# Row-maximum transposes widened to all 128 columns, and the attention-output transpose issued one step earlier from another PSUM bank

A Trainium2 kernel in raw Bass, reviewed for correctness before it was run.

## The reference

~~~python
import numpy as np
import jax
import jax.numpy as jnp
def _softmax(x, axis=-1):
    return jax.nn.softmax(x, axis=axis)
def _gelu(x):
    return jax.nn.gelu(x, approximate=True)
def _silu(x):
    return jax.nn.silu(x)
def _sigmoid(x):
    return jax.nn.sigmoid(x)
def _layernorm(x, axis=-1, eps=1e-05):
    m = jnp.mean(x, axis=axis, keepdims=True)
    v = jnp.var(x, axis=axis, keepdims=True)
    return (x - m) / jnp.sqrt(v + eps)
def _scatter_add(tgt, idx, src, axis=0):
    return tgt.at[idx].add(src)
def _segment_sum(src, seg, n):
    return jax.ops.segment_sum(src, seg, n)
kernel_name = 'mk_xattn_ffn_d1_seqx_r8_ae4e09'
def setup_inputs(seed: int=0):
    np.random.seed(seed)
    _w = jnp.asarray
    def _rec_inputs():
        import jax
        import jax.numpy as jnp
        _rk = jax.random.key(seed)
        x = 7.22e-05 + 1 * jax.random.normal(jax.random.fold_in(_rk, 1), (8, 128, 128), jnp.float32)
        _lenS = 128 - jax.random.randint(jax.random.fold_in(_rk, 7), (8,), 0, max(1, 128 // 4) + 1, jnp.int32)
        _lenS2 = 128 - jax.random.randint(jax.random.fold_in(_rk, 8), (8,), 0, max(1, 128 // 4) + 1, jnp.int32)
        _ctx_1024P = jax.random.normal(jax.random.fold_in(_rk, 11), (8, 16, 128), jnp.float32)
        _ctx_1024c = jax.random.dirichlet(jax.random.fold_in(_rk, 511), 0.3 * jnp.ones((16,), jnp.float32), (8, 128))
        _ctx_1024t = jnp.einsum('bsk,bkd->bsd', _ctx_1024c, _ctx_1024P)
        _ctx_1024t = _ctx_1024t * jax.lax.rsqrt(jnp.mean(jnp.square(_ctx_1024t)) + 1e-12) * 0.953939
        ctx_1024 = 4.13588e-05 + 0.999923 * (_ctx_1024t + 0.3 * jax.random.normal(jax.random.fold_in(_rk, 611), (8, 128, 128), jnp.float32))
        return (x, ctx_1024)
    x, ctx_1024 = _rec_inputs()
    def _L0_xattn_setup():
        import jax, jax.numpy as jnp
        import numpy as np
        N_HEAD = 16
        D_MODEL = 128
        D_K = D_MODEL // N_HEAD
        key = jax.random.key(seed)
        ks = jax.random.split(key, 11)
        B, S = (4, 256)
        s = 1.0 / np.sqrt(D_MODEL)
        return {'q': jax.random.normal(ks[0], (B, S, D_MODEL), jnp.float32), 'k': jax.random.normal(ks[1], (B, S, D_MODEL), jnp.float32), 'v': jax.random.normal(ks[2], (B, S, D_MODEL), jnp.float32), 'wq': jax.random.normal(ks[3], (D_MODEL, D_MODEL), jnp.float32) * s, 'bq': jax.random.normal(ks[4], (D_MODEL,), jnp.float32) * s, 'wk': jax.random.normal(ks[5], (D_MODEL, D_MODEL), jnp.float32) * s, 'bk': jax.random.normal(ks[6], (D_MODEL,), jnp.float32) * s, 'wv': jax.random.normal(ks[7], (D_MODEL, D_MODEL), jnp.float32) * s, 'bv': jax.random.normal(ks[8], (D_MODEL,), jnp.float32) * s, 'wo': jax.random.normal(ks[9], (D_MODEL, D_MODEL), jnp.float32) * s, 'bo': jax.random.normal(ks[10], (D_MODEL,), jnp.float32) * s}
    _L0_xattn_all = _L0_xattn_setup()
    _L0_xattn_in = {k: v for k, v in _L0_xattn_all.items() if k in ('wq', 'bq', 'wk', 'bk', 'wv', 'bv', 'wo', 'bo')}
    del _L0_xattn_all
    def _L0_ffn_setup():
        import jax, jax.numpy as jnp
        import numpy as np
        E = 32
        K = 4
        H = 128
        F = 128
        LIMIT = 7.0
        ALPHA = 1.702
        EPS = 1e-05
        def _rmsnorm(x, scale):
            t = x * jax.lax.rsqrt(jnp.mean(x * x, axis=-1, keepdims=True) + EPS)
            return t * scale
        def _swiglu(h):
            glu = jnp.minimum(h[..., ::2], LIMIT)
            lin = jnp.clip(h[..., 1::2], -LIMIT, LIMIT)
            return glu * jax.nn.sigmoid(ALPHA * glu) * (lin + 1.0)
        key = jax.random.key(seed)
        ks = jax.random.split(key, 8)
        B, S = (1, 128)
        x = jax.random.normal(ks[0], (B, S, H), dtype=jnp.float32)
        norm_scale = jnp.ones((H,), dtype=jnp.float32)
        gate_w = jax.random.normal(ks[1], (E, H), dtype=jnp.float32) * 0.02
        gate_b = jnp.zeros((E,), dtype=jnp.float32)
        w1 = jax.random.normal(ks[2], (E, 2 * F, H), dtype=jnp.float32) * 0.02
        b1 = jnp.zeros((E, 2 * F), dtype=jnp.float32)
        w2 = jax.random.normal(ks[3], (E, H, F), dtype=jnp.float32) * 0.02
        b2 = jnp.zeros((E, H), dtype=jnp.float32)
        return {'x': x, 'norm_scale': norm_scale, 'gate_w': gate_w, 'gate_b': gate_b, 'w1': w1, 'b1': b1, 'w2': w2, 'b2': b2}
    _L0_ffn_all = _L0_ffn_setup()
    _L0_ffn_in = {k: v for k, v in _L0_ffn_all.items() if k in ('norm_scale', 'gate_w', 'gate_b', 'w1', 'b1', 'w2', 'b2')}
    del _L0_ffn_all
    return {'x': x, 'ctx_1024': ctx_1024, 'L0_xattn_wq': _L0_xattn_in['wq'], 'L0_xattn_bq': _L0_xattn_in['bq'], 'L0_xattn_wk': _L0_xattn_in['wk'], 'L0_xattn_bk': _L0_xattn_in['bk'], 'L0_xattn_wv': _L0_xattn_in['wv'], 'L0_xattn_bv': _L0_xattn_in['bv'], 'L0_xattn_wo': _L0_xattn_in['wo'], 'L0_xattn_bo': _L0_xattn_in['bo'], 'L0_ffn_norm_scale': _L0_ffn_in['norm_scale'], 'L0_ffn_gate_w': _L0_ffn_in['gate_w'], 'L0_ffn_gate_b': _L0_ffn_in['gate_b'], 'L0_ffn_w1': _L0_ffn_in['w1'], 'L0_ffn_b1': _L0_ffn_in['b1'], 'L0_ffn_w2': _L0_ffn_in['w2'], 'L0_ffn_b2': _L0_ffn_in['b2']}
def reference(x, ctx_1024, L0_xattn_wq, L0_xattn_bq, L0_xattn_wk, L0_xattn_bk, L0_xattn_wv, L0_xattn_bv, L0_xattn_wo, L0_xattn_bo, L0_ffn_norm_scale, L0_ffn_gate_w, L0_ffn_gate_b, L0_ffn_w1, L0_ffn_b1, L0_ffn_w2, L0_ffn_b2):
    import jax
    import jax.numpy as jnp
    def _L0_xattn_ref(q, k, v, wq, bq, wk, bk, wv, bv, wo, bo):
        import jax, jax.numpy as jnp
        import numpy as np
        N_HEAD = 16
        D_MODEL = 128
        D_K = D_MODEL // N_HEAD
        B, S, _ = q.shape
        def proj(x, w, b):
            y = x @ w.T + b
            return y.reshape(B, -1, N_HEAD, D_K).transpose(0, 2, 1, 3)
        qh = proj(q, wq, bq)
        kh = proj(k, wk, bk)
        vh = proj(v, wv, bv)
        scale = jnp.sqrt(jnp.float32(D_K))
        scores = jnp.einsum('bhsd,bhtd->bhst', qh, kh) / scale
        attn = jax.nn.softmax(scores, axis=-1)
        out = jnp.einsum('bhst,bhtd->bhsd', attn, vh)
        out = out.transpose(0, 2, 1, 3).reshape(B, S, D_MODEL)
        return out @ wo.T + bo
    def _L0_ffn_ref(x, norm_scale, gate_w, gate_b, w1, b1, w2, b2):
        import jax, jax.numpy as jnp
        import numpy as np
        E = 32
        K = 4
        H = 128
        F = 128
        LIMIT = 7.0
        ALPHA = 1.702
        EPS = 1e-05
        def _rmsnorm(x, scale):
            t = x * jax.lax.rsqrt(jnp.mean(x * x, axis=-1, keepdims=True) + EPS)
            return t * scale
        def _swiglu(h):
            glu = jnp.minimum(h[..., ::2], LIMIT)
            lin = jnp.clip(h[..., 1::2], -LIMIT, LIMIT)
            return glu * jax.nn.sigmoid(ALPHA * glu) * (lin + 1.0)
        B, S, _ = x.shape
        t = _rmsnorm(x, norm_scale)
        g = t @ gate_w.T + gate_b
        tf = t.reshape(-1, H)
        gf = g.reshape(-1, E)
        T = tf.shape[0]
        vals, idx = jax.lax.top_k(gf, K)
        w = jax.nn.softmax(vals, axis=-1)
        combine = jnp.zeros((T, E), dtype=tf.dtype).at[jnp.arange(T)[:, None], idx].add(w)
        h1 = jnp.einsum('th,efh->tef', tf, w1) + b1
        h = _swiglu(h1)
        hw = h * combine[:, :, None]
        out = jnp.einsum('tef,ehf->th', hw, w2) + combine @ b2
        return x + out.reshape(B, S, H)
    x = x + _L0_xattn_ref(_layernorm(x, axis=-1), ctx_1024, ctx_1024, L0_xattn_wq, L0_xattn_bq, L0_xattn_wk, L0_xattn_bk, L0_xattn_wv, L0_xattn_bv, L0_xattn_wo, L0_xattn_bo)
    x = x + _L0_ffn_ref(_layernorm(x, axis=-1), L0_ffn_norm_scale, L0_ffn_gate_w, L0_ffn_gate_b, L0_ffn_w1, L0_ffn_b1, L0_ffn_w2, L0_ffn_b2)
    return x
_drawn_inputs = setup_inputs
def setup_inputs(seed=0):
    import zlib
    import numpy as np
    out = dict(_drawn_inputs(seed))
    spreads = {'L0_ffn_norm_scale': (1.0, 0.6),
     'L0_ffn_gate_b': (0.0, 0.46),
     'L0_ffn_b1': (0.0, 0.8),
     'L0_ffn_b2': (0.0, 0.336)}
    factors = {'L0_xattn_bq': 2.918, 'L0_xattn_bk': 8.0, 'L0_ffn_w1': 8.0, 'L0_ffn_w2': 7.645}
    for name, (base, spread) in spreads.items():
        noise = np.random.default_rng([zlib.crc32(name.encode()), seed]).standard_normal(out[name].shape)
        drawn = base * np.exp(spread * noise) if base else spread * noise
        out[name] = jnp.asarray(drawn.astype(out[name].dtype))
    for name, factor in factors.items():
        out[name] = (out[name] * factor).astype(out[name].dtype)
    return out
~~~

## The kernel before

This version passed the check below.

Parts that the change does not touch are left out, as marked.

~~~python
from contextlib import ExitStack
import numpy as np
import concourse.bass as bass
from concourse import mybir
F32 = mybir.dt.float32
BF16 = mybir.dt.bfloat16
I32 = mybir.dt.int32
U32 = mybir.dt.uint32
ALU = mybir.AluOpType
ACT = mybir.ActivationFunctionType
AX = mybir.AxisListType
P = 128
B = 8
D = 128
H = 16
DK = D // H
G = 4
HP = H // 2
E = 32
K = 4
FF = 128
TOK = B * P
C = 64
UNITS = 64
TILES = 48
PAIRS = TILES // 2
FIRST = E
SINGLES = E // 2
DOUBLE = UNITS - TILES
WB = 8
PE_ROWS = (1, 3, 5, 7)
U = 4
ITEMS = [(0,), (1,)] + [(2 * q, 2 * q + 1) for q in range(1, PAIRS)]
START = 3
BEFORE = [sum(map(len, ITEMS[:i])) for i in range(len(ITEMS) + 1)]
PARTS = ((0, 1), (1, 4), (4, 8))
ROW = D + 4
LIMIT = 7.0
ROUND = 3.0 * 2.0 ** 22
ALPHA = 1.702
EPS = 1e-5
C_ID, C_TRI, C_IOTA, C_BASE, C_CODE, C_P, C_DUMMY = 0, 128, 256, 288, 320, 352, 353
C_PAIR = C_DUMMY + TILES
C_NEXT, C_HALF, C_PART, C_MASK = C_PAIR + 1, C_PAIR + 2, C_PAIR + 3, C_PAIR + 4
C_BQ, C_BK, C_BV, C_END = C_MASK + 4, C_MASK + 8, C_MASK + 9, C_MASK + 11
C_BQF = C_MASK + 10
GH = H // G
SLOTS = 3
SUMMED = B - 3
def sent_back(i):
    return 16 * sum(len(ITEMS[j]) for j in range(i % U, i + 1, U))
def fetched(q):
    return 32 * (q // U + 1) - (16 if q % U == 0 else 0)
def shape_constants(bq, bk, bv):
    c = np.zeros((P, C_END), np.float32)
# ... lines 56 to 78 left out
def build(nc, x, ctxT, wqkvT, woT, bo, scale, gateT, gate_b, w12T, b12, blank, consts, out):
    ctx = ExitStack()
    def sb(name, shape, dt=F32):
        return ctx.enter_context(nc.sbuf_tensor(name, shape, dt))
    def sem(name):
        return ctx.enter_context(nc.semaphore(name))
    with ctx:
        routed = nc.dram_tensor("routed", (E * TOK, ROW), F32, kind="Internal").ap()
        returned = nc.dram_tensor("returned", (K * TOK + C * E + TILES * P, D), F32, kind="Internal").ap()
# ... lines 88 to 98 left out
        cst = sb("cst", [P, C_END])
        w12_sb = sb("w12_sb", [P, E, 2 * FF + D])
        wb = sb("wb", [P, WB, 2, 2 * FF + D])
        b_sb = sb("b_sb", [3 * E, 2 * FF + D])
        b_res = sb("b_res", [2 * E, 2, 2 * FF + D])
        bias_tab = sb("bias_tab", [P, 2 * FF + D], BF16)
        oh_first = sb("oh_first", [P, E], BF16)
        oh_unit = sb("oh_unit", [P, UNITS], BF16)
        tri_bf = sb("tri_bf", [P, P], BF16)
        sel = sb("sel", [P, GH, P], BF16)
        id_bf = sb("id_bf", [P, P], BF16)
        less_base = sb("less_base", [P, E], BF16)
        bo_full = sb("bo_full", [P, D])
        ones_bf = sb("ones_bf", [P, P], BF16)
        ones_f = sb("ones_f", [P, P])
        ident = cst[:, C_ID:C_ID + P]
        st1 = sb("st1", [P, B, 6])
        mv1 = sb("mv1", [P, B, 2])
        ve1 = sb("ve1", [P, B])
        rs1 = sb("rs1", [P, B])
        half_neg = sb("half_neg", [P, B])
        y_all = sb("y_all", [P, B, D])
        kT_sb = sb("kT_sb", [P, B, P])
        qm = sb("qm", [P, B, GH, P])
        diag_w = qm[:, 0:len(PE_ROWS), :, :]
        v_ext = sb("v_ext", [P, 2, H, 32])
        table_ahead = sb("table_ahead", [P, 1])
        mx = sb("mx", [P, G, 32], BF16)
        mx_words = mx[:, :, :].bitcast(F32)
        mx_parts = mx[:, :, :].rearrange("p g (c two) -> p g c two", two=2)
        mT_sb = sb("mT_sb", [P, P], BF16)
        pT = sb("pT", [P, 2, 2, HP // 2, P])
        oT = sb("oT", [P, G, P])
        rden = sb("rden", [P, H, 1])
        on = sb("on", [P, D])
        onT = sb("onT", [P, P])
        x2 = sb("x2", [P, B, D])
        st2 = sb("st2", [P, 6])
        mv2 = sb("mv2", [P, 2])
        ve2 = sb("ve2", [P, 1])
        rs2 = sb("rs2", [P, 1])
        xr = sb("xr", [P, B, D])
        st3 = sb("st3", [P, B, 6])
        mv3 = sb("mv3", [P, B, 2])
        ve3 = sb("ve3", [P, B])
        rs3 = sb("rs3", [P, B])
        a3 = sb("a3", [P, B])
        c3 = sb("c3", [P, B])
        tmp = sb("tmp", [P, D])
        rows = sb("rows", [P, SLOTS, K, ROW])
        tT = sb("tT", [P, P])
        top = sb("top", [P, B, 8])
        topi = sb("topi", [P, 8], U32)
        ew = sb("ew", [P, B, K])
        sw = sb("sw", [P, B])
        rsw = sb("rsw", [P, B])
        w_all = sb("w_all", [P, B, K])
        hot = sb("hot", [P, K, E])
        m_bf = sb("m_bf", [P, B - SUMMED, E], BF16)
        m_sum = sb("m_sum", [P, E], BF16)
        pl_hot = sb("pl_hot", [P, K, E])
        pos = sb("pos", [P, SLOTS, K], U32)
        cnt = sb("cnt", [UNITS, E])
        share = sb("share", [UNITS, E])
        whole = sb("whole", [UNITS, E])
        nt = sb("nt", [UNITS, E])
        ones_e = sb("ones_e", [UNITS, E])
        incl = sb("incl", [UNITS, E])
        excl = sb("excl", [UNITS, E])
        past = sb("past", [UNITS, E])
        plan = sb("plan", [UNITS, 4])
        ecol = sb("ecol", [UNITS, 1])
        e_hot = sb("e_hot", [UNITS, E])
        junk = sb("junk", [UNITS, 2, E])
        base_i = sb("base_i", [UNITS, 1])
        cnt_i = sb("cnt_i", [UNITS, 1])
        a_i = sb("a_i", [UNITS, 1])
        m_i = sb("m_i", [UNITS, 1])
        r0_i = sb("r0_i", [UNITS, 1])
        diag = sb("diag", [UNITS, 4, UNITS])
        tab = sb("tab", [1, 2, UNITS], I32)
        inv = sb("inv", [P, 3, TILES])
        aside = sb("aside", [P, TILES])
        xt = sb("xt", [P, TILES, ROW])
        xtT = sb("xtT", [P, 2, 2, P])
        glu = sb("glu", [P, 2, 2, FF])
        lin = sb("lin", [P, 2, 2, FF])
        sg = sb("sg", [P, 2, 2, FF])
        gs = sb("gs", [P, 2, 2, FF])
        hid = sb("hid", [P, 2, 2, FF])
        hidT = sb("hidT", [P, 2, 2, P])
        dest_all = sb("dest_all", [P, TILES], U32)
        fin = w12_sb[:, :, :].rearrange("p e c -> p (e c)")[:, 0:B * K * D].rearrange("p (b k d) -> p b k d", b=B, k=K)
        acc = y_all
        y_slots = [pT[:, i // 2, 1, 2 * (i % 2):2 * (i % 2) + 2, :] for i in range(U)]
        scores = [ctx.enter_context(nc.psum_tensor(f"scores{i}", [P, 1024], F32)) for i in range(2)]
        bank = [scores[0][:, 0:512], scores[0][:, 512:1024], scores[1][:, 0:512], scores[1][:, 512:1024]]
        bank += [ctx.enter_context(nc.psum_tensor(f"bank{i}", [P, 512], F32))[:, :] for i in range(4, 8)]
        mT_ps = [bank[4][:, 0:P], bank[6][:, 0:P]]
        v_ps = bank[7][:, 0:2 * D].rearrange("p (r d) -> p r d", r=2)
        onT_ps = bank[6][:, P:2 * P]
        wo_ps = bank[5][:, P:P + D]
        tT_ps = bank[5][:, 2 * P:3 * P]
        g_ps = bank[5][:, 3 * P:3 * P + E]
        rank_ps = bank[6][:, 2 * P:2 * P + E]
        bo_ps = bank[5][:, 0:P]
        tT_late = bank[1][:, 0:P]
        g_late = bank[0][:, 0:E]
        cst_ld = sem("cst_ld")
        qa_mm = sem("qa_mm")
        qb_mm = sem("qb_mm")
        kT_mm = sem("kT_mm")
        v_mm = sem("v_mm")
        qa_done = sem("qa_done")
        qb_done = sem("qb_done")
        kT_done = sem("kT_done")
        max_done = [sem("max_done0"), sem("max_done1")]
        split_done = [sem("split_done0"), sem("split_done1")]
        bo_mm = sem("bo_mm")
        bo_done = sem("bo_done")
        mT_mm = [sem("mT_mm0"), sem("mT_mm1")]
        mT_done = [sem("mT_done0"), sem("mT_done1")]
        rows_done = sem("rows_done")
        wqkv_ld = sem("wqkv_ld")
        ln_ld = sem("ln_ld")
        wo_ld = sem("wo_ld")
        ffw_ld = sem("ffw_ld")
        bias_ld = sem("bias_ld")
        filled = sem("filled")
        const_set = sem("const_set")
        pool_set = sem("pool_set")
        st1_done = sem("st1_done")
        mv1_done = sem("mv1_done")
        pool_turn = sem("pool_turn")
        dve_turn = sem("dve_turn")
        ve1_done = sem("ve1_done")
        rs1_done = sem("rs1_done")
        xbo_done = sem("xbo_done")
        bres_done = sem("bres_done")
        btab_set = sem("btab_set")
        btab_part = sem("btab_part")
        wb_ld = [sem(f"wb_ld{i}") for i in range(WB // 2)]
        y_done = sem("y_done")
        yT_mm = sem("yT_mm")
        yT_done = sem("yT_done")
        v_done = sem("v_done")
        x_ld = [sem(f"x_ld{i}") for i in range(3)]
        c_ld = [sem(f"c_ld{i}") for i in range(3)]
        s_mm = [sem("s_mm0"), sem("s_mm1")]
        st_mm = [sem("st_mm0"), sem("st_mm1")]
        exp_done = [sem("exp_done0"), sem("exp_done1")]
        pv_mm = sem("pv_mm")
        oT_done = sem("oT_done")
        o_mm = sem("o_mm")
        rden_done = sem("rden_done")
        on_done = sem("on_done")
        onT_mm = sem("onT_mm")
        onT_done = sem("onT_done")
        wo_mm = sem("wo_mm")
        x2_done = sem("x2_done")
        st2_done = sem("st2_done")
        mv2_done = sem("mv2_done")
        ve2_done = sem("ve2_done")
        rs2_done = sem("rs2_done")
        tmp_done = sem("tmp_done")
        code_set = sem("code_set")
        tT_mm = sem("tT_mm")
        tT_done = sem("tT_done")
        gate_mm = sem("gate_mm")
        g_done = sem("g_done")
        top_done = sem("top_done")
        topi_done = sem("topi_done")
        hot_done = sem("hot_done")
        m_done = sem("m_done")
        rank_mm = sem("rank_mm")
        msum_done = sem("msum_done")
        plhot_done = sem("plhot_done")
        pos_done = sem("pos_done")
        st3_done = sem("st3_done")
        mv3_done = sem("mv3_done")
        ve3_done = sem("ve3_done")
        rs3_done = sem("rs3_done")
        a3_done = sem("a3_done")
        xr_done = sem("xr_done")
        wsub_done = sem("wsub_done")
        ew_done = sem("ew_done")
        sw_done = sem("sw_done")
        rsw_done = sem("rsw_done")
        w_done = sem("w_done")
        sent = [sem(f"sent{i}") for i in range(SLOTS)]
        cnt_mm = sem("cnt_mm")
        plan_step = sem("plan_step")
        diag_done = sem("diag_done")
        plan_mm = sem("plan_mm")
        tab_done = sem("tab_done")
        inv_done = sem("inv_done")
        aside_done = sem("aside_done")
        first_ld = sem("first_ld")
        xa_ld = [sem(f"xa_ld{i}") for i in range(U)]
        xs_ld = [sem("xs_ld0"), sem("xs_ld1")]
        xb_ld = [sem("xb_ld0"), sem("xb_ld1")]
# ... lines 300 to 337 left out
        def weighted_sum(engine, bs):
            engine.wait_ge(w_done, 1)
            engine.wait_ge(xr_done, B)
            for k in range(K):
                for b in bs:
                    if k:
                        engine.wait_ge(acc_done[b], k)
                    else:
                        engine.wait_ge(fin_ld[b], 16)
                    engine.scalar_tensor_tensor(out=acc[:, b, :], in0=fin[:, b, k, :], scalar=w_all[:, b, k:k + 1],
                                                in1=acc[:, b, :] if k else xr[:, b, :],
                                                op0=ALU.mult, op1=ALU.add).then_inc(acc_done[b], 1)
        @block.sync
        def _(sp):
# ... lines 352 to 370 left out
            for q in range(PAIRS):
                d = q - SINGLES
                if d >= 0:
# ... lines 374 to 376 left out
                    row_q = row_d[0:2]
                else:
                    if q % 2 == 0 and q >= 4:
                        row_a = table(sp, mybir.EngineType.SP, 1, 2 * q, 4, E * TOK - C)
                    first = 2 * (q % 2) if q >= 4 else 2 * q
                    row_q = row_a[first:first + 2]
                if q >= U:
                    sp.wait_ge(xa_ld[q % U], fetched(q - U))
                for h in range(2):
                    landed = first_ld if q == 0 and h == 0 else xa_ld[q % U]
                    sp.dma_start(xt[0:C, 2 * q + h, :], routed[bass.ds(row_q[h], C), :]).then_inc(landed, 16)
                if q % 2 == 1 and 1 < q < SINGLES - 1:
# ... lines 389 to 402 left out
        def _(pool):
            pool.memset(half_neg[:, :], -0.5).then_inc(pool_set, 1)
            pool.memset(v_ext[:, :, :, :], 0.0).then_inc(pool_set, 1)
            pool.memset(mx[:, :, :], 0.0).then_inc(pool_set, 1)
            pool.memset(rows[:, :, :, D:ROW], 0.0).then_inc(pool_set, 1)
            pool.memset(bias_tab[:, :], 0.0).then_inc(btab_set, 1)
# ... lines 409 to 502 left out
        def _(act):
# ... lines 504 to 531 left out
            def round_bias(i):
                n = (3 - i) * E
                if i == 0:
                    act.wait_ge(bias_ld, 16)
                    act.wait_ge(btab_set, 1)
                else:
                    act.wait_ge(bres_done, i)
                src = b_res[0:n, i - 1, :] if i else b_sb[:, :]
                copy(bias_tab[0:n, :], src).then_inc(btab_part, 1)
            def exp_half(half, r):
                act.wait_ge(st_mm[half], r + 1)
                act.activation(pT[:, half, :, :, :], scores[half][:, :].rearrange("p (j i s) -> p j i s", j=2, i=HP // 2),
                               ACT.Exp, scale=float(DK) ** -0.5).then_inc(exp_done[half], 1)
            take_y(0, bank[0][:, 0:P])
            act.wait_ge(cst_ld, 16)
# ... lines 547 to 556 left out
            def take_on(c):
                act.wait_ge(onT_mm, c + 1)
                copy(onT[:, :], onT_ps).then_inc(onT_done, 1)
            def take_o(b):
                act.wait_ge(pv_mm, b + 1)
# ... lines 562 to 565 left out
            for s in range(B):
# ... lines 567 to 571 left out
                if b >= 0:
                    exp_half(1, b)
                act.wait_ge(mT_mm[0], a + 1)
                copy(mT_sb[0:64, :], mT_ps[0][0:64, :]).then_inc(mT_done[0], 1)
                if s == 0:
                    take_k(1, bank[6][:, P:4 * P])
# ... lines 578 to 588 left out
                if c >= 1:
                    take_t(c, tT_ps)
                act.wait_ge(mT_mm[1], a + 1)
                copy(mT_sb[64:128, :], mT_ps[1][64:128, :]).then_inc(mT_done[1], 1)
                if s == 0:
                    take_k(2, bank[7])
# ... lines 595 to 634 left out
                if START <= i < len(ITEMS) - 1:
                    take_rows(i + 1)
                if i < len(ITEMS):
                    n = len(ITEMS[i])
                    act.wait_ge(glu_done, i + 1)
                    act.activation(sg[:, par, 0:n, :], glu[:, par, 0:n, :], ACT.Sigmoid, scale=ALPHA).then_inc(sg_done, 1)
                if i >= 1:
                    n = len(ITEMS[i - 1])
                    act.wait_ge(y_mm, i)
                    if i - 1 >= U:
                        act.wait_ge(back[(i - 1) % U], sent_back(i - 1 - U))
                    copy(y_slots[(i - 1) % U][:, 0:n, :],
                         bank[3 - par][:, 0:n * D].rearrange("p (h d) -> p h d", h=n)).then_inc(ysb_done, 1)
            def fetch(u):
                if u % 4 == 0:
                    second.extend(table(act, mybir.EngineType.Activation, 0, TILES + u, 4, E - 1))
                act.dma_start(wb[:, u // 2, u % 2, :], w12T[:, bass.ds(second[u], 1), :]).then_inc(wb_ld[u // 4], 16)
            def spread_weights(j):
                if j == 0:
                    act.wait_ge(w_done, 1)
                for m in (2 * j, 2 * j + 1):
                    r, k = m // K, m % K
                    act.activation(diag_w[:, r, k, :], ident, ACT.Copy,
                                   scale=w_all[:, PE_ROWS[r], k:k + 1]).then_inc(diag_w_done, 1)
            second = []
            act.wait_ge(tab_done, 1)
            take_rows(0)
            take_rows(1)
            for i in range(len(ITEMS) + 1):
                pstep(i)
                if 4 <= i < 4 + 2 * WB:
                    fetch(i - 4)
                if SINGLES <= i < SINGLES + 8:
                    spread_weights(i - SINGLES)
            for i in range(len(ITEMS) - U, len(ITEMS)):
                act.wait_ge(back[i % U], sent_back(i))
            for b in PE_ROWS:
                load_kept(act, b)
            for i, b in enumerate(PE_ROWS):
                act.wait_ge(weighed_mm, i + 1)
                copy(acc[:, b, :], bank[i][:, 0:D]).then_inc(acc_done[b], K)
                store_out(act, b)
        @block.tensor
        def _(pe):
            def busy(k, b=7):
                for _ in range(k):
                    pe.matmul(bank[b], ones_bf[:, :], ones_bf[:, None, :].to_broadcast([P, 4, P]), start=True, stop=True)
            pe.wait_ge(const_set, 1)
            busy(9)
            def turn_y(i, dst):
                lo, hi = PARTS[i]
                pe.wait_ge(y_done, hi)
                for b in range(lo, hi):
                    ins = pe.transpose(dst[:, (b - lo) * P:(b - lo + 1) * P], y_all[:, b, :], ident)
                ins.then_inc(yT_mm, 1)
            def project_k(i, dst):
                lo, hi = PARTS[i]
                pe.wait_ge(c_ld[i], 16)
                pe.matmul(dst, wqkv_sb[:, D:2 * D], cT_all[:, lo:hi, :], start=True, stop=True).then_inc(kT_mm, 1)
            def project_q(i, dst):
                lo, hi = PARTS[i]
                pe.wait_ge(yT_done, i + 1)
                return pe.matmul(dst, wqkv_sb[:, 0:D], yT_all[:, lo:hi, :], start=True, stop=True)
            def project_v(r):
                pe.matmul(v_ps[:, r % 2, :], cT_all[:, r, :], wqkv_sb[:, 2 * D:3 * D], start=True, stop=True).then_inc(v_mm, 1)
            def group(g):
                return slice(32 * g, 32 * g + 32)
            def plain(g, r, j):
                return pe.matmul(bank[g][:, j * P:(j + 1) * P], qm[group(g), r, j, :], kT_sb[group(g), r, :],
                                 start=True, stop=True)
            def shift(g, j):
                pe.matmul(bank[g][:, j * P:(j + 1) * P], sel[group(g), j, :], mT_sb[group(g), :], start=True, stop=False)
            def shifted(g, r, j):
                return pe.matmul(bank[g][:, j * P:(j + 1) * P], kT_sb[group(g), r, :], qm[group(g), r, j, :],
                                 start=False, stop=True)
            def scores_block(half, row_plain, row_shifted):
                mine, other = (2 * half, 2 * half + 1), (2 - 2 * half, 3 - 2 * half)
                last = None
                for i in range(2 * GH):
                    if row_plain is not None and i < GH:
                        for g in mine:
                            last = plain(g, row_plain, i)
                        if i == GH - 1:
                            last.then_inc(s_mm[half], 1)
                    if row_shifted is not None:
                        for g in other:
                            if i % 2 == 0:
                                shift(g, i // 2)
                            else:
                                last = shifted(g, row_shifted, i // 2)
                        if i == 2 * GH - 1:
                            last.then_inc(st_mm[1 - half], 1)
            def weigh_values(half, par):
                for g in range(2):
                    for j in range(GH):
                        ins = pe.matmul(bank[7][32 * j:32 * j + 32, (2 * half + g) * P:(2 * half + g + 1) * P],
                                        v_ext[:, par, GH * (2 * half + g) + j, :], pT[:, half, g, j, :], start=True, stop=True)
                return ins
            def turn_max(half, r):
                pe.wait_ge(split_done[half], r + 1)
                pe.matmul(mT_ps[half][64 * half:64 * half + 64, :], mx[:, 2 * half:2 * half + 2, :], id_bf[:, :],
                          start=True, stop=True).then_inc(mT_mm[half], 1)
            def turn_on(c):
                pe.wait_ge(on_done, c + 1)
                pe.transpose(onT_ps, on[:, :], ident).then_inc(onT_mm, 1)
            def project_o(c):
                pe.wait_ge(xbo_done, c + 1)
                pe.matmul(wo_ps, ident, xbo[:, c, :], start=True, stop=False)
                pe.wait_ge(onT_done, c + 1)
                pe.matmul(wo_ps, onT[:, :], wo_sb[:, :], start=False, stop=True).then_inc(wo_mm, 1)
            def rank(e):
                pe.wait_ge(m_done, e + 1)
                pe.wait_ge(msum_done, min(e, SUMMED) + 2)
                pe.matmul(rank_ps, tri_bf[:, :], counts_of(e), start=True, stop=False)
                for late in range(SUMMED, e):
                    pe.matmul(rank_ps, ones_bf[:, :], counts_of(late), start=False, stop=False)
                pe.matmul(rank_ps, ones_bf[:, :], m_sum[:, :], start=False, stop=True).then_inc(rank_mm, 1)
            def turn_o(b):
                pe.wait_ge(oT_done, b + 1)
                for g in range(G):
                    ins = pe.transpose(bank[4][:, g * P:(g + 1) * P], oT[:, g, :], ident)
                ins.then_inc(o_mm, 1)
            def turn_t(c, dst):
                pe.wait_ge(tmp_done, c + 1)
                pe.transpose(dst, tmp[:, :], ident).then_inc(tT_mm, 1)
            def gate(c, dst):
                pe.wait_ge(tT_done, c + 1)
                pe.matmul(dst, tT[:, :], gate_sb[:, :], start=True, stop=True).then_inc(gate_mm, 1)
            pe.wait_ge(wqkv_ld, 16)
            project_k(0, bank[4][:, 0:P])
            pe.wait_ge(cst_ld, 16)
            turn_y(0, bank[0])
            busy(1)
            project_q(0, bank[2][:, 0:P]).then_inc(qb_mm, 1)
            busy(2)
            for s in range(B):
                a, b, c, e = s, s - 1, s - 2, s - 3
                if s == 0:
                    pe.wait_ge(kT_done, 1)
                    pe.wait_ge(qb_done, 1)
                if s == 1:
                    pe.wait_ge(kT_done, 2)
                    pe.wait_ge(qb_done, 4)
                if s == 4:
                    pe.wait_ge(qa_done, 2)
                    pe.wait_ge(qb_done, 8)
                if b >= 0:
                    pe.wait_ge(exp_done[0], b + 1)
                    pe.wait_ge(mT_done[1], b + 1)
                scores_block(0, a, b if b >= 0 else None)
                if s == 0:
                    scores_block(1, 0, None)
                    turn_y(1, bank[5])
                    project_k(1, bank[6][:, P:4 * P])
                    project_v(0)
                    project_v(1)
                    pe.wait_ge(const_set, 4)
                    turn_max(0, 0)
                    project_q(1, bank[5][:, 0:3 * P]).then_inc(qb_mm, 1)
                if s == 1:
                    pe.wait_ge(const_set, 5)
                    pe.wait_ge(wo_ld, 32)
                    pe.matmul(bo_ps, cst[:, C_BV:C_BV + 1].to_broadcast([P, P]), wo_sb[:, :],
                              start=True, stop=True).then_inc(bo_mm, 1)
                    pe.wait_ge(kT_done, 3)
                if c >= 0:
                    turn_on(c)
                if b >= 0:
                    if b >= 1:
                        pe.wait_ge(oT_done, b)
                    pe.wait_ge(v_done, b + 2 if b + 2 < B else B)
                    weigh_values(0, b % 2)
                if c >= 0:
                    if c >= 1:
                        pe.wait_ge(g_done, c)
                        project_o(c)
                if s >= 1:
                    turn_max(0, a)
                if b >= 0:
                    pe.wait_ge(exp_done[1], b + 1)
                    weigh_values(1, b % 2).then_inc(pv_mm, 1)
                if e >= 0:
                    rank(e)
                pe.wait_ge(mT_done[0], a + 1)
                scores_block(1, a if s else None, a)
                if s == 0:
                    pe.wait_ge(kT_done, 2)
                    turn_max(1, 0)
                    pe.wait_ge(v_done, 2)
                    project_k(2, bank[7])
                else:
                    if s == 1:
                        pe.wait_ge(bo_done, 1)
                        turn_y(2, bank[5])
                    if c == 0:
                        pe.wait_ge(qa_done, 2)
                        pe.wait_ge(qb_done, 8)
                        project_o(0)
                    turn_o(b)
                    if a < B - 1:
                        project_v(a + 1)
                    if c >= 1:
                        pe.wait_ge(x2_done, c + 1)
                        turn_t(c, tT_ps)
                    if e >= 0:
                        pe.wait_ge(plhot_done, e + 1)
                    turn_max(1, a)
                    if s == 1:
                        project_q(2, bank[5]).then_inc(qa_mm, 1)
                    if c == 0:
                        pe.wait_ge(x2_done, 1)
                        turn_t(c, tT_ps)
                    if c >= 0:
                        gate(c, g_ps)
            pe.wait_ge(exp_done[0], B)
            pe.wait_ge(mT_done[1], B)
            turn_on(B - 2)
            scores_block(0, None, B - 1)
            pe.wait_ge(onT_done, B - 1)
            rank(B - 3)
            pe.wait_ge(g_done, B - 2)
            project_o(B - 2)
            pe.wait_ge(oT_done, B - 1)
            weigh_values(0, (B - 1) % 2)
            pe.wait_ge(exp_done[1], B)
            weigh_values(1, (B - 1) % 2).then_inc(pv_mm, 1)
            turn_t(B - 2, tT_late)
            busy(1, 3)
            turn_o(B - 1)
            gate(B - 2, g_late)
            busy(2, 3)
            pe.wait_ge(plhot_done, B - 2)
            turn_on(B - 1)
            pe.wait_ge(x2_done, B - 1)
            busy(2, 3)
            project_o(B - 1)
            rank(B - 2)
            busy(3, 3)
            turn_t(B - 1, tT_late)
            busy(2, 3)
            pe.wait_ge(g_done, B - 1)
            gate(B - 1, g_late)
            busy(5, 3)
            pe.wait_ge(plhot_done, B - 1)
            rank(B - 1)
            pe.matmul(bank[7][0:UNITS, 0:E], ones_bf[:, 0:UNITS], m_sum[:, :], start=True, stop=False)
            for late in range(SUMMED, B):
                pe.matmul(bank[7][0:UNITS, 0:E], ones_bf[:, 0:UNITS], counts_of(late), start=False, stop=False)
            pe.matmul(bank[7][0:UNITS, 0:E], ones_bf[:, 0:UNITS], less_base[:, :], start=False, stop=True).then_inc(cnt_mm, 1)
            pe.wait_ge(plan_step, 2)
            busy(9)
            pe.wait_ge(diag_done, 1)
            pe.wait_ge(plhot_done, B)
            pe.matmul(bank[6][:, 0:4 * UNITS], ones_f[0:UNITS, :], diag[:, :, :], start=True, stop=True).then_inc(plan_mm, 1)
            def turn_rows(i):
                q = ITEMS[i][0] // 2
                if i == 0:
                    pe.wait_ge(first_ld, 16)
                else:
                    pe.wait_ge(xa_ld[q % U], fetched(q))
                if q >= SINGLES:
                    pe.wait_ge(xb_ld[(q - SINGLES) % 2], 32 * ((q - SINGLES) // 2 + 1))
                else:
                    pe.wait_ge(xs_ld[q // 2 % 2], 16 * (q // 4 + 1))
                for h, t in enumerate(ITEMS[i]):
                    ins = pe.transpose(bank[4 + i % 2][:, h * P:(h + 1) * P], xt[:, t, 0:D], ident)
                ins.then_inc(xtT_mm, 1)
            def bias(dst, t, cols):
                q, h = t // 2, t % 2
                u = TILES + 2 * (q - SINGLES) + h
                hot_b = oh_unit[:, u:u + 1] if q >= SINGLES else oh_first[:, t:t + 1]
                pe.matmul(dst[0:C, :], oh_unit[:, t:t + 1].to_broadcast([P, C]), bias_tab[:, cols], start=True, stop=False)
                pe.matmul(dst[C:P, :], hot_b.to_broadcast([P, C]), bias_tab[:, cols], start=True, stop=False)
            def product(dst, t, src, cols):
                q, h = t // 2, t % 2
                w_b = wb[:, q - SINGLES, h, cols] if q >= SINGLES else w12_sb[:, t, cols]
                pe.matmul(dst[0:C, :], src[:, 0:C], w12_sb[:, bass.ds(first_of[t], 1), cols], start=False, stop=True)
                return pe.matmul(dst[C:P, :], src[:, C:P], w_b, start=False, stop=True)
            def pstep(i):
                par = i % 2
                if i < len(ITEMS):
                    tiles = ITEMS[i]
                    q = tiles[0] // 2
                    if q >= SINGLES:
                        pe.wait_ge(wb_ld[(q - SINGLES) // 2], 64)
                    pe.wait_ge(xtT_done, i + 1)
                    if i >= 2:
                        pe.wait_ge(lin_done, i - 1)
                    for h, t in enumerate(tiles):
                        dst = bank[par][:, h * 2 * FF:(h + 1) * 2 * FF]
                        bias(dst, t, slice(0, 2 * FF))
                        ins = product(dst, t, xtT[:, par, h, :], slice(0, 2 * FF))
                    ins.then_inc(h_mm, 1)
                    if tiles[-1] % 4 == 3 and tiles[-1] < TILES - 1:
                        first_of.extend(table(pe, mybir.EngineType.PE, 0, tiles[-1] + 1, 4, E - 1))
                if 1 <= i < START:
                    pe.wait_ge(xtT_done, i)
                    turn_rows(i + 1)
                if i >= 1:
                    if i == 1:
                        pe.wait_ge(inv_done, 5)
                    if i >= 3:
                        pe.wait_ge(ysb_done, i - 2)
                    sums = [bank[3 - par][:, h * D:(h + 1) * D] for h in range(len(ITEMS[i - 1]))]
                    bias(sums[0], ITEMS[i - 1][0], slice(2 * FF, 2 * FF + D))
                    pe.wait_ge(hid_done, i)
                    if i >= 2:
                        pe.wait_ge(hidT_done, BEFORE[i - 1])
                    for h in range(len(ITEMS[i - 1])):
                        pe.transpose(bank[6 + h][:, 0:P], hid[:, 1 - par, h, :], ident).then_inc(hidT_mm, 1)
                    if START <= i < len(ITEMS) - 1:
                        pe.wait_ge(xtT_done, i)
                        turn_rows(i + 1)
                    for h, t in enumerate(ITEMS[i - 1]):
                        if h:
                            bias(sums[h], t, slice(2 * FF, 2 * FF + D))
                        pe.wait_ge(hidT_done, BEFORE[i - 1] + h + 1)
# ... lines 952 to 973 left out
            for i, b in enumerate(PE_ROWS):
                pe.matmul(bank[i][:, 0:D], ident, xr[:, b, :], start=True, stop=False)
            busy(24)
            for i, b in enumerate(PE_ROWS):
# ... lines 978 to 982 left out
        def _(dve):
# ... lines 984 to 1015 left out
            normalise(1)
            dve.tensor_copy(id_bf[:, :], ident).then_inc(const_set, 1)
            dve.tensor_scalar(sel[:, :, :], cst[:, C_IOTA:C_IOTA + GH, None].to_broadcast([P, GH, P]),
                              cst[:, C_PAIR:C_PAIR + 1], -1.0, ALU.is_equal, ALU.mult).then_inc(const_set, 1)
            def row_max(half, r):
                mine = slice(2 * half, 2 * half + 2)
                dve.wait_ge(s_mm[half], r + 1)
                if r >= 1:
                    dve.wait_ge(mT_mm[half], r)
                dve.tensor_reduce(mx_words[:, mine, 0:GH], scores[half][:, :].rearrange("p (g j t) -> p g j t", g=2, j=GH),
                                  AX.X, ALU.max).then_inc(max_done[half], 1)
                dve.wait_ge(max_done[half], r + 1)
                dve.tensor_tensor(mx_parts[:, mine, 0:GH, 0], mx_words[:, mine, 0:GH], mx_parts[:, mine, 0:GH, 1],
                                  ALU.subtract).then_inc(split_done[half], 1)
            def row_counts(e):
                dve.wait_ge(hot_done, e + 1)
# ... lines 1032 to 1249 left out
def kernel(x, ctx_1024, L0_xattn_wq, L0_xattn_bq, L0_xattn_wk, L0_xattn_bk, L0_xattn_wv, L0_xattn_bv,
# ... lines 1251 to 1257 left out
    arrays = {
# ... lines 1259 to 1266 left out
        "b12": np.tile(np.concatenate([b1, b2], axis=1), (3, 1)),
# ... lines 1268 to 1272 left out
    args = {k: nc.dram_tensor(f"in_{k}", v.shape, mybir.dt.from_np(v.dtype), kind="ExternalInput").ap()
            for k, v in arrays.items()}
    out = nc.dram_tensor("out_0", (TOK, D), F32, kind="ExternalOutput").ap()
# ... lines 1276 to 1279 left out
~~~

## The change

From the second row on, `turn_max` transposes the whole of `mx`, so the stationary operand is a full 128 columns and qualifies for fast weight load. `turn_on` for a row moves from the next trip to the end of the trip that ran `turn_o`, so ScalarE can pick up `onT` before the next score block finishes. `onT_ps` moves to bank 4, because bank 6 holds a fresh `mT_ps[1]` at that point. An extra `onT_done` wait protects bank 4 in the one trip where `project_o` comes late.

~~~diff
--- before.py
+++ after.py
@@ -195,9 +195,9 @@
         bank = [scores[0][:, 0:512], scores[0][:, 512:1024], scores[1][:, 0:512], scores[1][:, 512:1024]]
         bank += [ctx.enter_context(nc.psum_tensor(f"bank{i}", [P, 512], F32))[:, :] for i in range(4, 8)]
         mT_ps = [bank[4][:, 0:P], bank[6][:, 0:P]]
         v_ps = bank[7][:, 0:2 * D].rearrange("p (r d) -> p r d", r=2)
-        onT_ps = bank[6][:, P:2 * P]
+        onT_ps = bank[4][:, P:2 * P]
         wo_ps = bank[5][:, P:P + D]
         tT_ps = bank[5][:, 2 * P:3 * P]
         g_ps = bank[5][:, 3 * P:3 * P + E]
         rank_ps = bank[6][:, 2 * P:2 * P + E]
@@ -731,10 +731,13 @@
                                         v_ext[:, par, GH * (2 * half + g) + j, :], pT[:, half, g, j, :], start=True, stop=True)
                 return ins
             def turn_max(half, r):
                 pe.wait_ge(split_done[half], r + 1)
-                pe.matmul(mT_ps[half][64 * half:64 * half + 64, :], mx[:, 2 * half:2 * half + 2, :], id_bf[:, :],
-                          start=True, stop=True).then_inc(mT_mm[half], 1)
+                if r == 0:
+                    pe.matmul(mT_ps[half][64 * half:64 * half + 64, :], mx[:, 2 * half:2 * half + 2, :], id_bf[:, :],
+                              start=True, stop=True).then_inc(mT_mm[half], 1)
+                else:
+                    pe.matmul(mT_ps[half], mx[:, :, :], id_bf[:, :], start=True, stop=True).then_inc(mT_mm[half], 1)
             def turn_on(c):
                 pe.wait_ge(on_done, c + 1)
                 pe.transpose(onT_ps, on[:, :], ident).then_inc(onT_mm, 1)
             def project_o(c):
@@ -796,10 +799,8 @@
                     pe.wait_ge(wo_ld, 32)
                     pe.matmul(bo_ps, cst[:, C_BV:C_BV + 1].to_broadcast([P, P]), wo_sb[:, :],
                               start=True, stop=True).then_inc(bo_mm, 1)
                     pe.wait_ge(kT_done, 3)
-                if c >= 0:
-                    turn_on(c)
                 if b >= 0:
                     if b >= 1:
                         pe.wait_ge(oT_done, b)
                     pe.wait_ge(v_done, b + 2 if b + 2 < B else B)
@@ -807,8 +808,10 @@
                 if c >= 0:
                     if c >= 1:
                         pe.wait_ge(g_done, c)
                         project_o(c)
+                if c == 0:
+                    pe.wait_ge(onT_done, 1)
                 if s >= 1:
                     turn_max(0, a)
                 if b >= 0:
                     pe.wait_ge(exp_done[1], b + 1)
@@ -845,11 +848,11 @@
                         pe.wait_ge(x2_done, 1)
                         turn_t(c, tT_ps)
                     if c >= 0:
                         gate(c, g_ps)
+                    turn_on(b)
             pe.wait_ge(exp_done[0], B)
             pe.wait_ge(mT_done[1], B)
-            turn_on(B - 2)
             scores_block(0, None, B - 1)
             pe.wait_ge(onT_done, B - 1)
             rank(B - 3)
             pe.wait_ge(g_done, B - 2)
~~~

## The check

The check is the build for the chip, then a run in the instruction-level simulator with its race detector on. The run must end, and the outputs must be finite and agree with the reference within bounds. The ways it can end:

A. it passes
B. a data race: two accesses to the same memory (SBUF, PSUM or DRAM) that nothing orders, a PSUM bank conflict among them
C. a semaphore race: a wait that different increments can meet, or an increment or clear that is not ordered with a wait and can change what the wait sees
D. deadlock or hang: instructions wait on each other for ever, whether the build finds the cycle, the simulator stops, or the run times out
E. NaN or inf turns up in an output or on the way
F. wrong values: finite, but they differ from the reference by more than the check allows
G. a read of memory that was never written or still holds another tile's data, or an access out of bounds
H. the build refuses the kernel: no space, an operand or instruction that the hardware rules do not allow, or a check of the builder such as low-precision accumulation
I. the chip stops the program with an error

## The review, before the run

Only TensorE's program and one PSUM address change. The questions are what the wider `turn_max` now reads and writes, who uses bank 4, and whether the earlier `on_done` wait can be met.

**`mx` reads, half 0.** `turn_max(0, r)` with r >= 1 also reads groups 2 and 3.
- Their last writer is `row_max(1, r-1)`. TensorE already waited for it in `turn_max(1, r-1)` through `split_done[1]` >= r.
- Their next writer is `row_max(1, r)`, which waits `s_mm[1]` >= r+1. For r >= 1 that increment comes from `scores_block(1, a if s else None, a)`, after `turn_max(0, a)` in the same trip.
- Matmuls finish in program order, so the write follows the read. The passing kernel relies on the same order.

**`mx` reads, half 1.** `turn_max(1, r)` reads groups 0 and 1. The next writer, `row_max(0, r+1)`, waits `s_mm[0]` >= r+2, raised by `scores_block(0, r+1, ...)` in the next trip. This is ordered.

**Row 0.** Here `scores_block(1, 0, None)` raises `s_mm[1]` before `turn_max(0, 0)`, so a full read would race with `row_max(1, 0)`. The `if r == 0` branch keeps the half-width form.

**Shape and values.** `mx[:, :, :]` is 128 x (4 x 32), so output partition 32g+c is unchanged. ScalarE still copies only `[0:64]` of bank 4 and `[64:128]` of bank 6. The extra rows hold finite data that nobody reads. The Pool memset covers the columns the maxima do not fill.

**Bank 4.** The Trainium skill's PSUM page says collisions go by bank and quadrant, so each use is checked over the whole bank.
- `turn_max(0, a)` to ScalarE's copy: `mT_done[0]` >= a+1 is waited before `scores_block(1)`, and so before `turn_o(b)`.
- `turn_o(b)` to VectorE's normalisation: `turn_on(b)` waits `on_done` >= b+1, so that read has ended before columns P:2P are overwritten.
- `turn_on(b)` to `take_on(b)`: the next TensorE write is `turn_max(0, s+1)`. For c >= 1, `project_o(c)` before it waits `onT_done` >= c+1. For c = 0, `project_o(0)` comes later, and the new `pe.wait_ge(onT_done, 1)` covers it.
- Tail: `pe.wait_ge(onT_done, B - 1)` precedes `turn_o(B - 1)`. `project_o(B - 1)` waits `onT_done` >= 8 before `turn_rows` reuses bank 4.

**Bank 6.** `turn_max(1, a)` now also writes quadrants 0 and 1. `rank_ps` was already read on all partitions and is guarded by `plhot_done` >= e+1. `kT_done` >= 2 covers row 0. `mT_done[1]` >= b+1 at the top of the trip precedes `rank(e)`. No other matmul falls inside the rank accumulation.

**`on` and `onT` reuse.** `turn_on(b)` precedes `turn_o(b+1)`, whose `o_mm` VectorE needs before it rewrites `on`. `project_o(c)` precedes `turn_on(c+1)`, including c = 0 in trip 2, so ScalarE cannot overwrite `onT` early.

**Counts.** `turn_on` runs for 0..6 in trips 1..7 and once for 7 in the tail: eight increments, as before. Removing the tail's `turn_on(B - 2)` matches trip 7.

**Deadlock: least trust.** `turn_on(b)` now waits `on_done` before `scores_block(0, s+1)` instead of after it. If VectorE ran `row_max(0, s+1)` before normalising row b, both engines would stop. That part of VectorE's program is not shown.

The old order limits the risk. Nothing later than the old `turn_on` can feed `on_done`, so the first half score block is the only new candidate. `o_mm` for row b is raised well before it, right after `scores_block(1)`. The old placement ahead of `weigh_values(0)` also suits `on` being ready before the next `row_max(0)`.

ScalarE must likewise run `take_on(0)` before its trip-2 `mT_mm[0]` wait. For c >= 1 the old code already forced that order, and c = 0 most likely shares the line.

**Numerics.** The same products go to the same consumers.

Chances: A 0.82, B 0.05, C 0.01, D 0.08, E 0.01, F 0.01, G 0.01, H 0.01, I 0.00.

Forecast: A

## The result

The version passed the check. It also gave the right result on a Trainium2 chip.

## An earlier try

An earlier version of this change failed with a data race:

~~~text
PsumBankConflict: PSUM bank conflict (core 0): PE WRITE(bank6) and the earlier Activation READ(bank6) both use PSUM bank 6, partitions 64-95, and nothing orders them: the earlier instruction is Activation instruction #23 and engine PE is only synchronized with Activation instructions through #22. Two engines may not access one 2048-byte PSUM bank within the same 32-partition quadrant at the same time, reads included and whether or not their bytes overlap (here partitions 64-127 on Activation and 0-127 on PE): the bank is one single-ported RAM per partition and the hardware does not arbitrate. On trn2 the NEFF runs to completion and NRT reports TRAINIUM_NC_ERROR_TYPE_PSUM_COLLISION (NRT_EXEC_COMPLETED_WITH_ERR, code 1004), a colliding read can return corrupted data and a colliding Activation or DVE write is mostly dropped; measured for every pairing of a PE write, an Activation read or write and a DVE read or write in one block, clean across quadrants and across banks. Order the two with a semaphore wait, or put them on different banks. (neuron-cc's scheduler fences such pairs, in a pass concourse does not run; Tile serializes the accesses to each PSUM bank.)
[cut]
~~~

From that version to this one:

~~~diff
--- before.py
+++ after.py
@@ -190,19 +190,19 @@
         dest_all = sb("dest_all", [P, TILES], U32)
         fin = w12_sb[:, :, :].rearrange("p e c -> p (e c)")[:, 0:B * K * D].rearrange("p (b k d) -> p b k d", b=B, k=K)
         acc = y_all
         y_slots = [pT[:, i // 2, 1, 2 * (i % 2):2 * (i % 2) + 2, :] for i in range(U)]
         scores = [ctx.enter_context(nc.psum_tensor(f"scores{i}", [P, 1024], F32)) for i in range(2)]
         bank = [scores[0][:, 0:512], scores[0][:, 512:1024], scores[1][:, 0:512], scores[1][:, 512:1024]]
         bank += [ctx.enter_context(nc.psum_tensor(f"bank{i}", [P, 512], F32))[:, :] for i in range(4, 8)]
         mT_ps = [bank[4][:, 0:P], bank[6][:, 0:P]]
         v_ps = bank[7][:, 0:2 * D].rearrange("p (r d) -> p r d", r=2)
-        onT_ps = bank[6][:, P:2 * P]
+        onT_ps = bank[4][:, P:2 * P]
         wo_ps = bank[5][:, P:P + D]
         tT_ps = bank[5][:, 2 * P:3 * P]
         g_ps = bank[5][:, 3 * P:3 * P + E]
         rank_ps = bank[6][:, 2 * P:2 * P + E]
         bo_ps = bank[5][:, 0:P]
         tT_late = bank[1][:, 0:P]
         g_late = bank[0][:, 0:E]
         cst_ld = sem("cst_ld")
         qa_mm = sem("qa_mm")
@@ -803,18 +803,20 @@
                 if b >= 0:
                     if b >= 1:
                         pe.wait_ge(oT_done, b)
                     pe.wait_ge(v_done, b + 2 if b + 2 < B else B)
                     weigh_values(0, b % 2)
                 if c >= 0:
                     if c >= 1:
                         pe.wait_ge(g_done, c)
                         project_o(c)
+                if c == 0:
+                    pe.wait_ge(onT_done, 1)
                 if s >= 1:
                     turn_max(0, a)
                 if b >= 0:
                     pe.wait_ge(exp_done[1], b + 1)
                     weigh_values(1, b % 2).then_inc(pv_mm, 1)
                 if e >= 0:
                     rank(e)
                 pe.wait_ge(mT_done[0], a + 1)
                 scores_block(1, a if s else None, a)
~~~

## Which parts matter

Each of these was run through the same check:

- the change without its part at lines 199 to 199 (from `onT_ps = bank[6][:, P:2 * P]`) of the kernel before: failed with a data race ("PsumBankConflict: PSUM bank conflict (core 0): PE WRITE(bank6) and the earlier Activation READ(bank6) both use PSUM bank 6, partitions 64-95, and nothing orders them: the earlier instruction is Activation instruction #23 and engine PE is only synchronized with Activation instructions through #22. Two engines may not access one 2048-byte PSUM bank within the same 32-partition quadrant at the same time, reads included and whether or not their bytes overlap (here partitions 64-127 on Activation and 0-127 on PE): the bank is one single-ported RAM per partiti")
- the change without its part at lines 735 to 736 (from `pe.matmul(mT_ps[half][64 * half:64 * half + 64, :], mx[:, 2 * half:2 *`) of the kernel before: passed the check
- the change without its part at lines 811 to 811 (from `if s >= 1:`) of the kernel before: failed with a data race ("PsumBankConflict: PSUM bank conflict (core 0): PE WRITE(bank4) and the earlier Activation READ(bank4) both use PSUM bank 4, partitions 0-31, and nothing orders them: the earlier instruction is Activation instruction #27 and engine PE is only synchronized with Activation instructions through #24. Two engines may not access one 2048-byte PSUM bank within the same 32-partition quadrant at the same time, reads included and whether or not their bytes overlap (here partitions 0-127 on Activation and 0-127 on PE): the bank is one single-ported RAM per partition")

## Why

The version passed and gave the right result on a Trainium2 chip. The runs decide which new parts had to be there.

**Bank 6: why `onT_ps` had to move.** At the end of a trip the code runs `turn_max(1, a)` and later `turn_on(b)`. ScalarE copies the former with `copy(mT_sb[64:128, :], mT_ps[1][64:128, :])`. TensorE's next `mT_done[1]` wait comes only at the top of the following trip, with `pe.wait_ge(mT_done[1], b + 1)`, or at the top of the tail after the last trip. The old `turn_on` stood behind that wait and the new one stands before it.

With `onT_ps` left in bank 6, the check reports a bank 6 write on partitions 0-127 against a ScalarE read on 64-127. The message names no code line. By reading, the write is `turn_on`. The other printed full-height writers of bank 6 after such a copy, `rank`, the wide `turn_max(1, a)`, the plan matmul and the `hid` transposes in `pstep`, all come behind an `mT_done[1]` wait that covers it. The earlier try failed the same way. The run that kept bank 6 but had the `onT_done` wait failed too, so that wait is no substitute for `onT_ps = bank[4][:, P:2 * P]`.

**Bank 4: why the new address needs the `onT_done` wait.** `take_on` reads bank 4 on all 128 partitions. TensorE's next write there is `turn_max(0, a)` of the following trip. For c >= 1, `project_o(c)` comes first and waits `onT_done` >= c + 1. In trip s = 2, c is 0 and `project_o(0)` comes only after `scores_block(1, ...)`, so nothing ordered the two. `pe.wait_ge(onT_done, 1)` does. Without it the check reports a bank 4 race, ScalarE read 0-127 against TensorE write 0-127.

The columns are disjoint, `0:P` against `P:2 * P`. That does not help: the Trainium skill's PSUM page puts the conflict at bank and quadrant.

**Other users of bank 4.** `turn_o(b)` comes after `pe.wait_ge(mT_done[0], a + 1)`, so the maximum's copy has ended. `turn_on(b)` waits `on_done` >= b + 1, which by its use follows VectorE's read of `turn_o`'s output; those VectorE lines are left out, and the passing race check covers them. In the tail, `pe.wait_ge(onT_done, B - 1)` precedes `turn_o(B - 1)`.

**The wide `turn_max`.** The change without it passed, so correctness does not depend on it. For r >= 1 the added operand columns are stable. Half 0 reads groups 2 and 3, whose next writer waits for `s_mm[1]` from a later `scores_block(1, ...)`. Half 1 reads groups 0 and 1, whose next writer waits for `s_mm[0]` of the next trip.

For r = 0, `scores_block(1, 0, None)` has already released `row_max(1, 0)`, so a full read in `turn_max(0, 0)` would be unordered with it. Dropping that branch was not run.

**Order of waits.** In code order `turn_on(b)` now stands before `scores_block(0, s + 1, s)`. Had VectorE placed `row_max(0, s + 1)` before normalising row b, TensorE would wait for `on_done` while VectorE waited for `s_mm[0]`. The run ended, so VectorE does not.

**Not settled.** `turn_on` at its old place with the other parts kept was not run. The narrow `turn_max` without the `onT_done` wait was not run either. No timing is shown, so any gain is open.

## On a chip

The result states that this version gave the right output on a Trainium2 chip, so correctness there rests on that run and not only on the simulator. Still open is whether the wider stationary operand and the earlier transpose save time: the skill's tensor engine page ties fast weight load to 128 weights of a non-fp32 dtype, but no timing is shown.

## The review in hindsight

The forecast was right. The deciding step was the walk over bank 4, sorted by c: "For c = 0, `project_o(0)` comes later, and the new `pe.wait_ge(onT_done, 1)` covers it." The run without that wait failed on exactly that bank, with a full-height ScalarE read against a full-height TensorE write.

The bank 6 cause is in the intent, "because bank 6 holds a fresh `mT_ps[1]` at that point", and the earlier try and the run with line 199 left out confirm it. The review's own bank 6 paragraph looks only at who still uses the bank and does not say that the missing wait is `mT_done[1]`, which comes at the top of the next trip.

The deadlock doubt was placed well: it named the one block of TensorE work that `turn_on` was moved ahead of, and left a fair chance where VectorE's code was not visible. For c = 0 on ScalarE it wrote "most likely shares the line", which was marked as unproven; the passing run closes it.

## What to carry to other kernels

When an instruction is issued earlier, list every wait that used to stand before it and ask which of its buffers relied on that wait; here one `mT_done[1]` wait at the top of a trip was protecting bank 6. When the fix is to move the buffer to another bank, check the new bank's next writer in every trip, the first ones above all, since a prologue trip may run the guarding call later than the steady state does. Judge PSUM sharing by bank and quadrant: disjoint columns did not save any of the failing runs.
